# A change to a kernel

A Trainium2 kernel in raw Bass. Each change is traced through the code before it is run; then its result is given, and at the end why.

## The inputs

From the reference program:

~~~python
kernel_name = 'mk_metaformer_d4_conv_nhwc256_r4_afb31f'
~~~

The reference program's inputs, by name, type and shape:

~~~text
x: float32 [16, 16, 16, 64]
L0_conv_w1: float32 [64]
L0_conv_b1: float32 [1]
L0_conv_w2: float32 [64]
L0_conv_b2: float32 [1]
L0_conv_w3: float32 [64]
L0_conv_b3: float32 [1]
L0_ffn_attention_mask: float32 [8, 1, 1, 1024]
L0_ffn_wr: float32 [64, 1]
L0_ffn_br: float32 [1]
L0_ffn_w1: float32 [64, 256]
L0_ffn_b1: float32 [256]
L0_ffn_w2: float32 [256, 64]
L0_ffn_b2: float32 [64]
L1_conv_om_kernel: float32 [3, 3, 64, 27]
L1_conv_om_bias: float32 [27]
L1_conv_kernel: float32 [576, 64]
L1_conv_bias: float32 [64]
L1_ffn_gate_w: float32 [64, 8]
L1_ffn_gate_b: float32 [8]
L1_ffn_W1: float32 [8, 64, 128]
L1_ffn_b1: float32 [8, 128]
L1_ffn_W2: float32 [8, 128, 64]
L1_ffn_b2: float32 [8, 64]
L2_conv_W: float32 [64, 64]
L2_ffn_router_w: float32 [8, 64]
L2_ffn_w1: float32 [8, 64, 64]
L2_ffn_b1: float32 [8, 64]
L2_ffn_w2: float32 [8, 64, 64]
L2_ffn_b2: float32 [8, 64]
L3_conv_w: float32 [64, 64, 3, 3]
L3_conv_b: float32 [64]
L3_conv_u1: complex64 [64, 1, 1, 1]
L3_conv_u2: complex64 [1, 64, 1, 1]
L3_conv_u3: complex64 [1, 1, 3, 1]
L3_ffn_Wr: float32 [64, 8]
L3_ffn_br: float32 [8]
L3_ffn_ln_g: float32 [8, 64]
L3_ffn_ln_b: float32 [8, 64]
L3_ffn_W1: float32 [8, 64, 256]
L3_ffn_b1: float32 [8, 256]
L3_ffn_W2: float32 [8, 256, 64]
L3_ffn_b2: float32 [8, 64]
~~~

## The kernel

This version passes the check below. Parts that the changes do not touch are left out, as marked.

~~~python
from contextlib import ExitStack
import concourse.bass as bass
from concourse import mybir
F32 = mybir.dt.float32
F32R = mybir.dt.float32r
BF16 = mybir.dt.bfloat16
I32 = mybir.dt.int32
ALU = mybir.AluOpType
ACT = mybir.ActivationFunctionType
AX = mybir.AxisListType
P = 128
C = 64
IMG = 16
NT = 4
BLK = NT * P
PIX = IMG * IMG
E = 8
# ... lines 18 to 26 left out
MOE = {3: 8, 5: 4, 7: 16}
CHUNK0 = {1: 0, 3: 16, 5: 80, 7: 112}
MOE0 = {3: 0, 5: 8, 7: 16}
PAIRS = E // 2
PAIR0 = {3: 0, 5: 32, 7: 64}
STEP0 = {0: 0, 1: 4, 2: 8, 5: 16}
CREDIT = 2
PAIR_CREDIT = 4
def units_of(s):
    if s == 5:
        return [(c,) for c in range(MOE[s])]
    return [(c, c + 1) for c in range(0, MOE[s], 2)]
# ... lines 39 to 45 left out
def metaformer(nc, a, out):
    ctx = ExitStack()
    with ctx:
        def sb(name, shape, dt=F32):
            return ctx.enter_context(nc.sbuf_tensor(name, shape, dt))
        def sem(name):
            return ctx.enter_context(nc.semaphore(name))
        banks = ctx.enter_context(nc.psum_tensor("banks", [P, 8, 512], F32))
        bank = [banks[:, i, :] for i in range(8)]
# ... lines 55 to 57 left out
        VT = [sb(f"VT{u}", [C, BLK]) for u in range(2)]
        VS = [sb(f"VS{u}", [P, BLK], F32R) for u in range(2)]
# ... lines 60 to 81 left out
        before = sb("before", [P, 2, PIX])
# ... lines 83 to 100 left out
        Ex = view(scratch, 4 * BLK, (NT, PIX))
# ... lines 102 to 110 left out
        wrow = sb("wrow", [P, BLK])
# ... lines 112 to 116 left out
        tmp = sb("tmp", [P, NT, C])
        OMK = view(scratch, 0, (TAPS, 3 * TAPS))
        OMK_hi = sb("OMK_hi", [P, TAPS, 3 * TAPS], F32R)
        OMK_lo = sb("OMK_lo", [P, TAPS, 3 * TAPS], F32R)
        omb = sb("omb", [3 * TAPS, 1])
        omt = sb("omt", [3 * TAPS, BLK])
        KC = view(scratch, 256, (TAPS, C))
        KC_hi = sb("KC_hi", [P, TAPS * C], F32R)
        KC_lo = sb("KC_lo", [P, TAPS * C], F32R)
        kcb = sb("kcb", [P, 1])
        emask = sb("emask", [P, NT, TAPS])
        mask = sb("mask", [P, NT, TAPS])
        hats = sb("hats", [P, 2, NT * TAPS, IMG])
        rest = sb("rest", [P, 2, NT * TAPS, IMG])
        offs = sb("offs", [P, NT, 2 * TAPS])
        HB = [sb(f"HB{u}", [P, NT * TAPS, HAT], BF16) for u in range(2)]
        HT = sb("HT", [HAT, 2, 2, BLK], BF16)
        XR = sb("XR", [P, 3, BLK])
        S = view(scratch, 0, (3, 2, BLK))
        Z = [view(region, u * NT * TAPS * C, (NT, TAPS * C)) for u in range(2)]
        Wg = {3: sb("Wg3", [P, E]), 5: sb("Wg5", [P, E]), 7: sb("Wg7", [C, E])}
        bg = {3: sb("bg3", [P, E]), 7: sb("bg7", [P, E])}
        W1 = {1: view(region, 0, (2, P)), 3: view(region, 256, (E, P)), 5: view(region, 1280, (E // 2, P)),
              7: view(region, 1792, (2 * E, P))}
        W1_hi = {s: sb(f"W1_hi{s}", [P, W1[s].shape[1], P], F32R) for s in W1}
        W1_lo = {s: sb(f"W1_lo{s}", [P, W1[s].shape[1], P], F32R) for s in W1}
        W2 = {3: sb("W2_3", [P, E, C]), 5: sb("W2_5", [P, E // 2, 2 * C]), 7: sb("W2_7", [P, 2 * E, C])}
        b1 = {3: sb("b1_3", [P, E]), 5: sb("b1_5", [P, E // 2]), 7: sb("b1_7", [P, 2 * E])}
        b2 = {3: sb("b2_3", [P, PAIRS]), 5: sb("b2_5", [P, PAIRS]), 7: sb("b2_7", [P, PAIRS])}
        wgrow = sb("wgrow", [E, C])
        lng = sb("lng", [E, 2, C])
        lngT = sb("lngT", [P, 2, E])
        hid = view(scratch, 0, (4, BLK))
        lg = sb("lg", [P, NT, E])
        ex = sb("ex", [P, NT, E])
        mx = sb("mx", [P, NT])
        sc = sb("sc", [P, NT, E])
        oh1 = sb("oh1", [P, NT, E])
        oh2 = sb("oh2", [P, NT, E])
        l2 = sb("l2", [P, NT, E])
        zz = sb("zz", [P, NT])
        m2 = sb("m2", [P, NT])
        ex2 = sb("ex2", [P, NT])
        cwf = sb("cwf", [P, NT, E])
        cw = [sb(f"cw{u}", [P, NT, 2 * E], F32R) for u in range(2)]
        cwT = sb("cwT", [2 * E, BLK], F32R)
# ... lines 163 to 168 stand in the diff
        inv2 = [sb(f"inv2{u}", [P, NT]) for u in range(2)]
        relu = [view(region, 2 * BLK * u, (2, BLK)) for u in range(2)]
        sim = [view(region, 2 * BLK * (2 + u), (2, BLK)) for u in range(2)]
        tval = [sb(f"tval{u}", [P, NT, C]) for u in range(2)]
        Ko = sb("Ko", [C, C, TAPS])
        Ki = sb("Ki", [C, TAPS, C])
        Ki_hi = sb("Ki_hi", [P, TAPS, C], F32R)
        Ki_lo = sb("Ki_lo", [P, TAPS, C], F32R)
        c6b = sb("c6b", [P, C])
        ct = sb("ct", [C, BLK])
        ubc = sb("ubc", [P, 3, 2])
        va = sb("va", [C, 2])
        vb = sb("vb", [C, 2])
        vc = sb("vc", [P, 2, 3])
        dc = sb("dc", [P, 2, 2, 3])
        qv = sb("qv", [P, 2, TAPS])
        T1 = sb("T1", [C, 2, TAPS])
        U = sb("U", [C, 3, TAPS])
        msum = sb("msum", [P, 2 * TAPS + 4])
        Mm = sb("Mm", [P, 2, TAPS])
        cp = sb("cp", [P, 2, 2, TAPS])
        cs = sb("cs", [P, 2, TAPS])
        cs3 = sb("cs3", [P, 2, 3])
        sqv = sb("sqv", [P, 2, 2, 3])
        sq3 = sb("sq3", [P, 2, 3])
        bsq = sb("bsq", [C, 2])
        asq = sb("asq", [C, 2])
        au = sb("au", [C, 2])
        nsq = sb("nsq", [P, 4])
        nrm = sb("nrm", [P, 4])
        half = sb("half", [P, 4])
        minus1 = sb("minus1", [P, 1])
        scl = sb("scl", [P, 12])
        invsig = sb("invsig", [P, 1])
        x_loaded = sem("x_loaded")
        first_loaded = sem("first_loaded")
        w_loaded = sem("w_loaded")
        w2_zeroed = sem("w2_zeroed")
        vec_step = sem("vec_step")
        pool_step = sem("pool_step")
        consts_ready = sem("consts_ready")
        set_pe = sem("set_pe")
        set_vec = sem("set_vec")
        var_ready = sem("var_ready")
        rstd_ready = sem("rstd_ready")
        v_ready = sem("v_ready")
        v_turned = sem("v_turned")
        vt_ready = sem("vt_ready")
        var2_ready = sem("var2_ready")
        rstd2_ready = sem("rstd2_ready")
        xn_ready = sem("xn_ready")
        xn_turned = sem("xn_turned")
        xt_ready = sem("xt_ready")
        hi_ready = sem("hi_ready")
        vp_ready = sem("vp_ready")
        omt_psum = sem("omt_psum")
        omt_ready = sem("omt_ready")
        yt_ready = sem("yt_ready")
        y_turned = sem("y_turned")
        block_done = sem("block_done")
        a_rows = sem("a_rows")
        a_bias = sem("a_bias")
        a_exp = sem("a_exp")
        a_feat = sem("a_feat")
        a_gate = sem("a_gate")
        b_row = sem("b_row")
        h_psum = sem("h_psum")
        h_ready = sem("h_ready")
        l2_done = sem("l2_done")
        y_ready = sem("y_ready")
        logits_ready = sem("logits_ready")
        lg_ready = sem("lg_ready")
        ex_ready = sem("ex_ready")
        cw_ready = sem("cw_ready")
        cw_turned = sem("cw_turned")
        cwt_ready = sem("cwt_ready")
        wide_psum = sem("wide_psum")
# ... lines 246 to 251 stand in the diff
        dist_ready = sem("dist_ready")
        dist_abs = sem("dist_abs")
        hat_made = sem("hat_made")
        hb_ready = sem("hb_ready")
        hb_done = sem("hb_done")
        z_psum = sem("z_psum")
        z_copied = sem("z_copied")
        ht_psum = sem("ht_psum")
        ht_ready = sem("ht_ready")
        xr_psum = sem("xr_psum")
        xr_ready = sem("xr_ready")
        yr_psum = sem("yr_psum")
        s_ready = sem("s_ready")
        s_used = sem("s_used")
        e_psum = sem("e_psum")
        t_psum = sem("t_psum")
        relu_ready = sem("relu_ready")
        sim_ready = sem("sim_ready")
        tval_ready = sem("tval_ready")
        ch_req = sem("ch_req")
        ch_pe = sem("ch_pe")
        ch_act = sem("ch_act")
        sig_ready = sem("sig_ready")
        stored = sem("stored")
        x_v = a["x"].rearrange("b h w c -> (b h w) c").rearrange("(t p) c -> p t c", p=P)
        out_v = out.rearrange("b h w c -> (b h w) c").rearrange("(t p) c -> p t c", p=P)
        def row(ap):
            return ap.rearrange("(o n) -> o n", o=1)
        def col(ap):
            return ap.rearrange("(n o) -> n o", o=1)
        def bcast(ap, n):
            return row(ap).to_broadcast([n, ap.shape[0]])
        first_loads = [
            (gbias[:, 0:1], bcast(a["L0_conv_b1"], P)), (gbias[:, 1:2], bcast(a["L0_conv_b2"], P)),
            (gbias[:, 2:3], bcast(a["L0_conv_b3"], P)), (gbias[:, 3:4], bcast(a["L0_ffn_br"], P)),
            (Ko[:], a["L3_conv_w"].rearrange("o i h w -> o i (h w)")),
            (va[:], a["u1"]), (vb[:], a["u2"]),
            (ubc[:].rearrange("p h r -> p (h r)"), bcast(a["u3"].rearrange("h r -> (h r)"), P)),
        ]
        loads = [
            (W2b[:], a["L0_ffn_w2"].rearrange("(n p) c -> p n c", p=P)),
            (b1b[:], a["L0_ffn_b1"].rearrange("(n p) -> p n", p=P)), (b2b[:], row(a["L0_ffn_b2"])),
            (omb[:], col(a["L1_conv_om_bias"])),
            (bg[3][:], bcast(a["L1_ffn_gate_b"], P)),
            (W2[3][:], a["L1_ffn_W2"].rearrange("e h c -> h e c")),
            (b1[3][:], a["L1_ffn_b1"].rearrange("e h -> h e")),
# ... lines 298 to 339 left out
        def turned_hats(j):
            return bank[7][0:HAT, j * BLK // 2:(j + 1) * BLK // 2].bitcast(BF16)
# ... lines 342 to 357 left out
        def _(pool):
            steps = [0]
            def link(ins):
                steps[0] += 1
                ins.then_inc(pool_step, 1)
                pool.wait_ge(pool_step, steps[0])
# ... lines 364 to 478 left out
                sums = msum[:, 2 * TAPS:].rearrange("p (v r) -> p v r", r=2)
                add(nsq[:, 2:4], sums[:, :, 0], sums[:, :, 1])
                link(pool.tensor_tensor(nrm[:], nsq[:], half[:], ALU.pow))
                inverse(0, nrm[:, 0:1], None)
                inverse(1, nrm[:, 1:2], factor(0))
                mul(factor(3), factor(0), factor(1))
                mul(factor(4), factor(3), factor(0))
                inverse(5, nrm[:, 2:3], factor(4))
                mul(factor(6), factor(4), factor(5))
                mul(factor(7), factor(4), factor(6))
                inverse(8, nrm[:, 3:4], factor(7))
                mul(factor(9), factor(7), factor(8))
                mul(factor(10), factor(9), factor(6))
                pool.tensor_scalar(Mm[:].rearrange("p r k -> p (r k)"), msum[:, 0:2 * TAPS], factor(10), None, ALU.mult)
                pool.tensor_scalar(vc[:, 0], dc[:, 1, 0], factor(3), None, ALU.mult)
                pool.tensor_scalar(vc[:, 1], dc[:, 1, 1], factor(3), -1.0, ALU.mult, ALU.mult)
                link(pool.tensor_scalar(va[:], au[:], scl[0:C, 9:10], None, ALU.mult))
                pool.nop().then_inc(ch_req, 1)
            def rewind():
                pool.sem_clear(pool_step)
                steps[0] = 0
            pool.wait_ge(first_loaded, 16 * (2 + len(first_loads)))
            link(pool.tensor_scalar(vb[:, 1:2], vb[:, 1:2], -1.0, None, ALU.mult))
            link(pool.tensor_copy(vc[:], ubc[:].rearrange("p h r -> p r h")))
            pool.nop().then_inc(ch_req, 1)
            pool.wait_ge(ch_act, 2)
            link(pool.tensor_copy(Mm[:].rearrange("p r k -> p (r k)"), msum[:, 0:2 * TAPS]))
            rewind()
            def sigma():
                d_step()
                squares(1)
                link(pool.tensor_tensor(nrm[:, 0:1], nsq[:, 0:1], half[:, 0:1], ALU.pow))
                link(pool.tensor_scalar(factor(0), nrm[:, 0:1], 1e-12, None, ALU.add))
                link(pool.tensor_tensor(factor(1), nsq[:, 0:1], minus1[:], ALU.pow))
                pool.tensor_tensor(invsig[:], factor(0), factor(1), ALU.mult).then_inc(sig_ready, 1)
            def prep(b, s):
                if s == 8:
                    return
                pool.wait_ge(var_ready, b + (NB * s + 1))
                pool.tensor_tensor(rstd[:], vareps[:], neghalf[:], ALU.pow).then_inc(rstd_ready, 1)
                if s == 7:
                    pool.wait_ge(var2_ready, b + 1)
                    pool.tensor_tensor(rstd[:], vareps[:], neghalf[:], ALU.pow).then_inc(rstd2_ready, 1)
            def powers(m, s):
                pool.wait_ge(lg_ready, m + 1)
                if s == 3:
                    pool.tensor_tensor(ex[:].rearrange("p t e -> p (t e)"), euler[:],
# ... lines 526 to 531 stand in the diff
                    first_half = step is not None and (u == 0 or s == 2)
                    second_half = step is not None and (u == 1 or s == 2)
                    if s not in MOE and first_half:
                        seg1(step)
                    if s in (0, 1) and second_half:
                        seg3(step)
                    if u == 0:
                        prep(i * 2 + 2 - wrap, s_next)
                    elif not wrap:
                        prep(i * 2 + 3, s)
                    if s in MOE and first_half:
                        seg1(step)
                    if s in MOE and (u == 0 or not wrap):
# ... lines 545 to 555 stand in the diff
                prep(1, s)
                if s == 0:
                    front()
                    rewind()
                if s in MOE:
                    powers(MOE0[s], s)
                if s == 6:
                    sigma()
                trips(pool, s, body)
        @block.scalar
        def _(act):
            def copy_turned(dst, ready):
                for h in range(2):
                    ins = act.activation(dst.rearrange("c (m h n) -> c m h n", m=2, h=2)[:, :, h, :],
                                         bank[6][h * C:(h + 1) * C, 0:2 * P].rearrange("c (m n) -> c m n", m=2), ACT.Copy)
                ins.then_inc(ready, 1)
            def pad(b, s, u):
                act.wait_ge(vt_ready, b + (NB * s + 1))
                act.activation(VP[u][:, :, 1:IMG + 1, 1:IMG + 1],
                               VS[u][:].rearrange("c (m y x) -> c m y x", m=2, y=IMG), ACT.Copy).then_inc(vp_ready, 1)
            def prep_router(b, s, u):
                act.wait_ge(v_turned, b + (NB * s + 1 + CREDIT))
                if s in (4, 7):
                    copy_turned(VT[u][:], vt_ready)
            def prep(b, s, u, padded=True, routed=False):
                if not routed:
                    prep_router(b, s, u)
                if s == 7:
                    act.wait_ge(xn_turned, b + 1)
                if s in SPLIT0:
                    copy_turned(VS[u][0:C], hi_ready)
                if s in PADDED and padded:
                    pad(b, s, u)
            def slot1(n):
                act.wait_ge(ch_pe, n * 3 + 3)
                act.activation(T1[:], bank[6][0:C, 256:256 + 2 * TAPS].rearrange("p (k r) -> p r k", r=2),
                               ACT.Copy).then_inc(ch_act, 1)
            def slot2(n):
                act.wait_ge(ch_pe, n * 3 + 4)
                v = bank[6][0:C, 256:256 + 2 * TAPS].rearrange("p (k r) -> p r k", r=2)
                act.activation(U[:, 0, :], v[:, 1, :], ACT.Copy, scale=-1.0)
                act.activation(U[:, 1:3, :], v, ACT.Copy).then_inc(ch_act, 1)
            def slot3(n):
                act.wait_ge(ch_pe, n * 3 + 5)
                act.activation(msum[:], bank[6][:, 280:280 + 2 * TAPS + 4], ACT.Copy).then_inc(ch_act, 1)
            def prep_ahead(i, u, s, s_next, wrap):
                if u == 0 and s_next < 8:
                    prep(i * 2 + 2 - wrap, s_next, 0)
                elif u == 1 and not wrap:
                    prep(i * 2 + 3, s, 1)
            def gate_stage(i, s, s_next, wrap):
                for u in range(2):
                    b = i * 2 + u
                    act.wait_ge(a_bias, b + 1)
                    for t in range(NT):
                        ins = act.activation(Ex[:, t, :], bank[2 * u][:, (t // 2) * PIX:(t // 2 + 1) * PIX], ACT.Exp,
                                             bias=ebias[:, t:t + 1], scale=x1[:, t:t + 1],
# ... lines 613 to 620 left out
            def hidden(i, u, s, c, func, bias):
                per = 2 if s == 1 else MOE[s]
# ... lines 623 to 657 left out
            def ht_out(g, slot, taps):
                act.wait_ge(ht_psum, g + 1)
                act.activation(HT[:, slot, 0:taps, :].rearrange("r k n -> r (k n)"),
                               bank[7][0:HAT, 0:taps * BLK // 2].bitcast(BF16), ACT.Copy).then_inc(ht_ready, 1)
# ... lines 662 to 681 left out
            def deform_stage(i, s, s_next, wrap):
                for u in range(2):
# ... lines 684 to 706 left out
                    elif not wrap:
# ... lines 708 to 729 left out
            def gelus(i, u, s, unit):
                per = MOE[s]
# ... lines 732 to 740 left out
            def wide_out(p, j):
                act.wait_ge(wide_psum, p + 1)
                act.wait_ge(pair_used, p + 1)
                act.activation(cwide[:, j, :], bank[4][:, :], ACT.Copy).then_inc(wide_copied, 1)
            def expert_start(s):
                gelus(0, 0, s, units_of(s)[0])
                prep(1, s, 1)
                cw_out(MOE0[s])
            def expert_stage(i, s, s_next, wrap):
                units = units_of(s)
                for u in range(2):
                    m = i * 2 + (MOE0[s] + u)
                    p = i * (2 * PAIRS) + (PAIR0[s] + u * PAIRS)
                    more = u == 0 or not wrap
                    for q, unit in enumerate(units):
# ... lines 756 to 760 left out
                        elif more:
# ... lines 762 to 766 left out
                        if s == 7 and more and not (wrap and u == 0) and q == 5:
                            prep_router(i * 2 + (u + 2), s, u)
                    if u == 0 and s_next < 8:
                        prep(i * 2 + 2 - wrap, s_next, 0, routed=(s == 7))
                    elif u == 1 and not wrap:
                        prep(i * 2 + 3, s, 1, routed=(s == 7))
                    if more:
                        cw_out(m + 1)
            def similarities(m, u):
                for j in range(2):
                    act.wait_ge(e_psum, m + (j + 1))
                    act.activation(relu[u][:, j, :], bank[2 * u + j][:, :], ACT.Relu).then_inc(relu_ready, 1)
                act.wait_ge(relu_ready, m + 2)
                act.activation(sim[u].rearrange("p m n -> p (m n)"), relu[u].rearrange("p m n -> p (m n)"),
                               ACT.Square).then_inc(sim_ready, 1)
            def attention_stage(i, s, s_next, wrap):
                for u in range(2):
                    if u == 0 or not wrap:
                        similarities(i * 4 + 2 * (u + 1), 1 - u)
                    prep_ahead(i, u, s, s_next, wrap)
            def conv_stage(i, s, s_next, wrap):
                for u in range(2):
                    prep_ahead(i, u, s, s_next, wrap)
            act.preload_act_table(ACT.Exp)
            slot2(-1)
            act.wait_ge(ch_pe, 2)
            act.activation(msum[:, 0:2 * TAPS], bank[6][:, 280:280 + 2 * TAPS], ACT.Copy).then_inc(ch_act, 1)
            prep(0, 0, 0)
            prep(1, 0, 1)
            trips(act, 0, gate_stage)
            act.preload_act_table(ACT.Gelu_apprx_tanh)
            prep(1, 1, 1)
            trips(act, 1, topk_stage)
            act.preload_act_table(ACT.Exp)
            deform_start(2)
            trips(act, 2, deform_stage)
            act.preload_act_table(ACT.Gelu)
            for s, stage in enumerate((expert_stage, attention_stage, expert_stage, conv_stage, expert_stage), 3):
                if s in MOE:
                    expert_start(s)
                else:
                    prep(1, s, 1)
                if s == 4:
                    similarities(0, 0)
                trips(act, s, stage)
        @block.tensor
        def _(pe):
            pe.sem_inc(v_turned, CREDIT)
            pe.sem_inc(l2_done, 4)
            pe.sem_inc(s_used, 3)
            pe.wait_ge(consts_ready, 2)
            pe.wait_ge(first_loaded, 16 * (2 + len(first_loads)))
            for k in range(TAPS):
                ins = pe.transpose(bank[k // 8][0:C, (k % 8) * C:(k % 8 + 1) * C], Ko[:, :, k], ident[0:C, 0:C])
            ins.then_inc(set_pe, 1)
            def later_weights():
                pe.wait_ge(w_loaded, 16 * len(loads))
                pe.transpose(bank[2][0:C, 0:E], wgrow[:], ident[0:E, 0:E])
                for j in range(2):
                    ins = pe.transpose(bank[2][0:C, E * (j + 1):E * (j + 2)], lng[:, j, :], ident[0:E, 0:E])
                ins.then_inc(set_pe, 1)
                pe.wait_ge(set_vec, 2)
                for c in range(MOE[7]):
                    ins = pe.matmul(bank[3][:, c:c + 1], W1[7][0:C, c, :], lngT[0:C, 1, c // 2:c // 2 + 1],
                                    start=True, stop=True)
                ins.then_inc(set_pe, 1)
                pe.wait_ge(set_vec, 3)
            def times(weights, vec):
                for k in range(TAPS):
                    ins = pe.matmul(bank[6][0:C, 256 + 2 * k:258 + 2 * k], weights(k), vec[:], start=True, stop=True)
                ins.then_inc(ch_pe, 1)
            def contract(vec):
                m = bank[6][:, 280:280 + 2 * TAPS]
                pe.matmul(m, vec[:, 0:1].to_broadcast([C, P]), U[:, 0:2, :].rearrange("p r k -> p (r k)"),
                          start=True, stop=False)
                pe.matmul(m, vec[:, 1:2].to_broadcast([C, P]), U[:, 1:3, :].rearrange("p r k -> p (r k)"),
                          start=False, stop=True).then_inc(ch_pe, 1)
            def slot1(n):
                pe.wait_ge(ch_req, n * 3 + 1)
                pe.matmul(bank[6][:, 276:277], ones[0:C, 0:P], ones[0:C, 0:1], start=True, stop=True)
                times(lambda k: Ko[:, :, k], va)
            def slot2(n):
                pe.wait_ge(ch_act, n * 3 + 3)
                pe.wait_ge(ch_req, n * 3 + 2)
                pe.matmul(bank[6][:, 298:300], ones[0:C, 0:P], bsq[:], start=True, stop=True)
                times(lambda k: Ki[:, k, :], vb)
            def slot3(n):
                pe.wait_ge(ch_act, n * 3 + 4)
                pe.wait_ge(ch_req, n * 3 + 3)
                pe.matmul(bank[6][:, 300:302], ones[0:C, 0:P], asq[:], start=True, stop=True)
                contract(au)
            pe.wait_ge(set_vec, 1)
            pe.wait_ge(ch_req, 1)
            times(lambda k: Ki[:, k, :], vb)
            pe.wait_ge(ch_act, 1)
            contract(va)
            pe.wait_ge(ch_act, 2)
            def turn_v(b, s, u):
                if s or not isinstance(b, int) or b:
# ... lines 866 to 884 left out
            def prep_ahead(part, i, u, s, s_next, wrap):
                if u == 0 and s_next < 8:
                    part(i * 2 + 2 - wrap, s_next, 0)
                elif u == 1 and not wrap:
# ... lines 889 to 1007 left out
            def deform_stage(i, s, s_next, wrap):
                for u in range(2):
# ... lines 1010 to 1020 left out
                    def tap(k):
# ... lines 1022 to 1026 left out
                        elif k % 2:
                            pe.wait_ge(s_ready, n + (k - 1 + 1 + 3))
                        elif k == 2:
# ... lines 1030 to 1066 left out
                    elif not wrap:
# ... lines 1068 to 1098 left out
                    if not wrap:
                        pe.wait_ge(vp_ready, b + 3)
                        pe.wait_ge(z_copied, z + NT)
                        offsets(u)
                        pe.wait_ge(omt_ready, b + 3)
                    pe.wait_ge(yt_ready, b + 1)
                    turn_output(bank[1][:, PIX:2 * PIX])
                    if not wrap:
                        turn_offsets()
            def logits(m, s, u):
                for t in range(NT):
                    v = VT[u][:, t * P:(t + 1) * P] if s == 7 else tokens(u, t)
                    ins = pe.matmul(bank[7][:, E * t:E * (t + 1)], v, Wg[s][:], start=True, stop=True)
                ins.then_inc(logits_ready, 1)
            def first(i, u, s, unit):
                per = MOE[s]
                for c in unit:
                    n = i * (2 * per) + (CHUNK0[s] + u * per + c)
                    w = weight_of(s, c)
                    pe.wait_ge(h_ready, n + 1)
                    exact(bank[c % 2][:, :], W1_hi[s][:, w, :], W1_lo[s][:, w, :], u % 2).then_inc(h_psum, 1)
            def second(i, u, s, q):
                per, units = MOE[s], units_of(s)
                unit = units[q]
                j = pair_of(s, unit[0])
                p = i * (2 * PAIRS) + (PAIR0[s] + u * PAIRS + j)
                opens = q == 0 or pair_of(s, units[q - 1][0]) != j
                closes = q + 1 == len(units) or pair_of(s, units[q + 1][0]) != j
                pe.wait_ge(h_ready, i * (2 * per) + (CHUNK0[s] + u * per + unit[-1] + 1 + CREDIT))
                if opens:
                    pe.wait_ge(pair_used, p + (PAIR_CREDIT - 1))
                for c in unit:
                    w = weight_of(s, c)
                    h = c % 2
                    y = bank[2 + j % 2][:, :] if s == 5 else bank[2 + j % 2][h * C:(h + 1) * C, :]
                    ins = pe.matmul(y, W2[s][:, w, :], hid[:, c % 4, :], start=opens, stop=closes, skip_group_check=True)
                    ins.then_inc(l2_done, 1)
            def turn_cw(m, p, u):
                pe.wait_ge(cw_ready, m + 1)
                pe.wait_ge(wide_copied, p + 1)
                for t in range(NT):
                    ins = pe.transpose(bank[4][0:2 * E, t * P:(t + 1) * P], cw[u][:, t, :].bitcast(F32), ident[:])
                ins.then_inc(cw_turned, 1)
            def widen(m, p, j):
                if j == 0:
                    pe.wait_ge(cwt_ready, m + 1)
# ... lines 1145 to 1157 stand in the diff
                    pe.wait_ge(xt_ready, 1)
                else:
                    pe.wait_ge(vt_ready, NB * s + 1)
                first(0, 0, s, units_of(s)[0])
                pe.wait_ge(vt_ready, NB * s + 1)
                logits(MOE0[s], s, 0)
                prep(1, s, 1)
                turn_cw(MOE0[s], PAIR0[s], 0)
            def expert_stage(i, s, s_next, wrap):
                units = units_of(s)
                for u in range(2):
                    b = i * 2 + u
                    m = b + MOE0[s]
                    p = i * (2 * PAIRS) + (PAIR0[s] + u * PAIRS)
                    more = u == 0 or not wrap
                    for q, unit in enumerate(units):
                        j = pair_of(s, unit[0])
                        if q == 0 or pair_of(s, units[q - 1][0]) != j:
                            widen(m, p + j, j)
                        if q + 1 < len(units):
                            first(i, u, s, units[q + 1])
                        elif more:
                            if s == 7:
                                pe.wait_ge(xt_ready, b + 2)
                            first(i, u + 1, s, units[0])
                        if q == 0 and more:
                            pe.wait_ge(vt_ready, b + (NB * s + 2))
                            pe.wait_ge(lg_ready, m + 1)
                            logits(m + 1, s, 1 - u)
                        second(i, u, s, q)
                        if s in STEP0 and q == 0:
                            if not more:
                                pe.wait_ge(vt_ready, NB * (s + 1) + 1)
                            (slot1 if u == 0 else slot3)(i + STEP0[s])
                        if s in STEP0 and u == 0 and q == 2:
                            slot2(i + STEP0[s])
                        if s == 7 and q == 5:
                            prep_ahead(turn_v, i, u, s, s_next, wrap)
                    if s in STEP0:
                        pe.wait_ge(ch_act, i * 3 + (3 * STEP0[s] + (4 if u == 0 else 5)))
                    if s != 7:
                        prep_ahead(turn_v, i, u, s, s_next, wrap)
# ... lines 1200 to 1206 stand in the diff
                                    start=True, stop=True)
                ins.then_inc(t_psum, 1)
                for t in range(NT):
                    m = t // 2
                    ins = pe.matmul(bank[2 * u + m][:, (t % 2) * PIX:(t % 2 + 1) * PIX], VT[u][:, t * P:(t + 1) * P],
                                    VT[u][:, m * PIX:(m + 1) * PIX], start=True, stop=True)
                    if t % 2:
                        ins.then_inc(e_psum, 1)
            def attention_start(s):
                attention_products(0)
                prep(1, s, 1)
            def attention_stage(i, s, s_next, wrap):
                for u in range(2):
                    b = i * 2 + u
                    if u == 0 or not wrap:
                        pe.wait_ge(vt_ready, b + (NB * s + 2))
                        pe.wait_ge(tval_ready, b + 1)
                        pe.wait_ge(relu_ready, i * 4 + (2 * u + 2))
                        attention_products(1 - u)
                    pe.wait_ge(block_done, b + (NB * s + 1))
                    pe.wait_ge(sim_ready, b + 1)
                    pe.wait_ge(tval_ready, b + 1)
                    for t in range(NT):
                        m = t // 2
                        for j in range(2):
                            o = j * PIX + (t % 2) * P
                            ins = pe.matmul(bank[4 + u][:, t * C:(t + 1) * C], sim[u][:, m, o:o + P], tval[u][:, 2 * m + j, :],
                                            start=(j == 0), stop=(j == 1))
                    ins.then_inc(y_ready, 1)
                    prep_ahead(prep, i, u, s, s_next, wrap)
            def conv_stage(i, s, s_next, wrap):
                for u in range(2):
                    b = i * 2 + u
                    pe.wait_ge(vp_ready, b + (NB + 1))
                    pe.wait_ge(block_done, b + (NB * s + 1))
                    for k in range(TAPS):
                        for j, kernel in enumerate((Ki_hi, Ki_lo)):
                            ins = pe.matmul(bank[4 + u][0:C, :], kernel[:, k, :], window(u, slice(0, 2), k),
                                            start=(k == 0 and j == 0), stop=(k == TAPS - 1 and j == 1))
                    ins.then_inc(y_ready, 1)
                    prep_ahead(prep, i, u, s, s_next, wrap)
                    pe.wait_ge(yt_ready, b + (NB + 1))
                    pe.matmul(bank[2 + u][:, PIX:PIX + 1], ones[0:C, 0:P], ones[0:C, 0:1], start=True, stop=True)
                    for t in range(NT):
                        ins = pe.transpose(bank[2 + u][:, t * C:(t + 1) * C], ct[:, t * P:(t + 1) * P], ident[0:C, 0:C])
                    ins.then_inc(y_turned, 1)
            prep(0, 0, 0)
            for s, stage in enumerate((gate_stage, topk_stage, deform_stage, expert_stage, attention_stage,
# ... lines 1255 to 1259 left out
                elif s in MOE:
                    expert_start(s)
                elif s == 0:
                    gate_start(s)
                elif s == 4:
# ... lines 1265 to 1271 left out
        def _(vec):
# ... lines 1273 to 1278 left out
            def link(ins):
                mark(ins)
                settle()
            def rewind():
                if steps[0]:
                    settle()
                vec.sem_clear(vec_step)
                steps[0] = 0
            vec.sem_inc(block_done, CREDIT)
            vec.sem_inc(h_ready, CREDIT)
            vec.sem_inc(pair_used, PAIR_CREDIT)
            vec.sem_inc(wide_copied, 1)
            vec.sem_inc(s_ready, 3)
# ... lines 1292 to 1297 left out
            mark(vec.tensor_tensor(fold[:], ident[:, 0:C], ident[:, C:P], ALU.add))
# ... lines 1299 to 1311 left out
            rewind()
            def later_weights():
# ... lines 1314 to 1334 left out
                mark(vec.tensor_tensor(b1[7][:], b1[7][:], bank[3][:, 0:MOE[7]], ALU.add))
# ... lines 1336 to 1342 left out
                rewind()
# ... lines 1344 to 1380 left out
            def ahead(part, i, u, s, s_next, wrap):
                if u == 0 and s_next < 8:
                    b, s2 = i * 2 + 2 - wrap, s_next
                elif u == 1 and not wrap:
# ... lines 1385 to 1393 left out
            def gate_stage(i, s, s_next, wrap):
                for u in range(2):
# ... lines 1396 to 1431 left out
                    rewind()
            def topk_stage(i, s, s_next, wrap):
                for u in range(2):
# ... lines 1435 to 1462 left out
                    rewind()
# ... lines 1464 to 1495 left out
            def products(n, k, p):
# ... lines 1497 to 1499 left out
                xr = XR[:, k % 3, :].rearrange("p (o n) -> p o n", o=1).to_broadcast([P, 2, BLK])
                vec.tensor_tensor(S[:, k % 3], pair(p), xr, ALU.mult).then_inc(s_ready, 1)
            def deform_start(s):
# ... lines 1503 to 1510 left out
                rewind()
            def deform_stage(i, s, s_next, wrap):
                for u in range(2):
# ... lines 1514 to 1548 left out
                    rewind()
# ... lines 1550 to 1573 left out
                link(vec.tensor_tensor(oh2[:], sc[:], wide(mx[:]), ALU.is_equal))
            def weigh(m, s, u):
                vec.wait_ge(ex_ready, m + 1)
                if s == 3:
                    mark(vec.tensor_reduce(zz[:], ex[:], AX.X, ALU.add))
                    link(vec.tensor_tensor(oh1[:], oh1[:], oh2[:], ALU.add))
                    mark(vec.reciprocal(zz[:], zz[:]))
                    link(vec.tensor_tensor(oh1[:], oh1[:], ex[:], ALU.mult))
                else:
                    mark(vec.tensor_scalar(zz[:], ex2[:], 1.0, None, ALU.add))
                    link(vec.tensor_tensor(oh2[:], oh2[:], wide(ex2[:]), ALU.mult))
                    mark(vec.reciprocal(zz[:], zz[:]))
                    link(vec.tensor_tensor(oh1[:], oh1[:], oh2[:], ALU.add))
                link(vec.tensor_tensor(cwf[:], oh1[:], wide(zz[:]), ALU.mult))
                link(vec.tensor_copy(cw[u][:, :, 0:E], cwf[:]))
                vec.tensor_tensor(cw[u][:, :, E:2 * E], cwf[:], cw[u][:, :, 0:E].bitcast(F32), ALU.subtract).then_inc(cw_ready, 1)
            def weight(i, j, s, u):
                per = MOE[s]
                last = max(c for c in range(per) if pair_of(s, c) == j)
                p = i * (2 * PAIRS) + (PAIR0[s] + u * PAIRS + j)
                vec.wait_ge(l2_done, i * (2 * per) + (CHUNK0[s] + u * per + last + 1 + 4))
                vec.wait_ge(wide_copied, p + 2)
                vec.scalar_tensor_tensor(weighted[:, u, j, :], bank[2 + j % 2][:, :], b2[s][:, j:j + 1], cwide[:, j, :],
                                         ALU.add, ALU.mult).then_inc(pair_used, 1)
            def expert_start(s):
                prep_stats(1, s)
                choose(MOE0[s], s)
                prep_norm(1, s, 1)
                weigh(MOE0[s], s, 0)
                prep_split(1, s, 1)
                rewind()
            def expert_stage(i, s, s_next, wrap):
                for u in range(2):
                    b = i * 2 + u
                    m = b + MOE0[s]
                    more = u == 0 or not wrap
                    ahead(prep_stats, i, u, s, s_next, wrap)
                    weight(i, 0, s, u)
                    if more:
                        choose(m + 1, s)
                    if s == 5:
                        link(vec.tensor_tensor(xblock(b), xblock(b), V[u][:], ALU.add))
                    weight(i, 1, s, u)
                    ahead(prep_norm, i, u, s, s_next, wrap)
                    weight(i, 2, s, u)
                    if more:
                        weigh(m + 1, s, 1 - u)
                    weight(i, 3, s, u)
                    ahead(prep_split, i, u, s, s_next, wrap)
                    vec.wait_ge(out_psum, m + 1)
                    vec.tensor_tensor(xblock(b), xblock(b), bank[5][:, 0:NT * C].rearrange("p (t c) -> p t c", t=NT),
                                      ALU.add).then_inc(block_done, 1)
                    rewind()
                    vec.wait_ge(block_done, b + (NB * s + 1 + CREDIT))
            def attention_values(b, u):
                link(vec.tensor_tensor(tmp[:], V[u][:], V[u][:], ALU.mult))
                link(vec.tensor_reduce(ssq[:], tmp[:], AX.X, ALU.add))
                link(vec.tensor_scalar(ssq[:], ssq[:], 1e-12, None, ALU.max))
                link(vec.reciprocal(inv2[u][:], ssq[:]))
                vec.wait_ge(t_psum, b + 1)
                vec.tensor_tensor(tval[u][:], bank[7][:, 256:512].rearrange("p (t c) -> p t c", t=NT), scale_of(u),
                                  ALU.mult).then_inc(tval_ready, 1)
            def scale_of(u):
                return inv2[u][:].rearrange("p (t o) -> p t o", o=1).to_broadcast([P, NT, C])
            def attention_stage(i, s, s_next, wrap):
                for u in range(2):
                    b = i * 2 + u
                    ahead(prep_stats, i, u, s, s_next, wrap)
                    if u == 0 or not wrap:
                        attention_values(b + 1, 1 - u)
                    ahead(prep_norm, i, u, s, s_next, wrap)
                    vec.wait_ge(y_ready, b + 1)
                    link(vec.tensor_tensor(tmp[:], bank[4 + u][:, 0:256].rearrange("p (t c) -> p t c", t=NT), scale_of(u), ALU.mult))
                    vec.tensor_tensor(xblock(b), xblock(b), tmp[:], ALU.add).then_inc(block_done, 1)
                    ahead(prep_split, i, u, s, s_next, wrap)
                    rewind()
                    vec.wait_ge(block_done, b + (NB * s + 1 + CREDIT))
            def conv_stage(i, s, s_next, wrap):
                for u in range(2):
                    b = i * 2 + u
                    ahead(prep_stats, i, u, s, s_next, wrap)
                    link(vec.tensor_tensor(tmp[:], xblock(b), c6b[:].rearrange("p (o c) -> p o c", o=1).to_broadcast([P, NT, C]),
                                           ALU.add))
                    ahead(prep_norm, i, u, s, s_next, wrap)
                    ahead(prep_split, i, u, s, s_next, wrap)
                    vec.wait_ge(y_ready, b + (NB + 1))
                    vec.tensor_copy(ct[:], bank[4 + u][0:C, :]).then_inc(yt_ready, 1)
                    vec.wait_ge(sig_ready, 1)
                    vec.wait_ge(y_turned, b + (NB + 1))
                    vec.scalar_tensor_tensor(xblock(b), bank[2 + u][:, 0:PIX].rearrange("p (t c) -> p t c", t=NT),
                                             invsig[:, 0:1], tmp[:], ALU.mult, ALU.add).then_inc(block_done, 1)
                    rewind()
                    vec.wait_ge(block_done, b + (NB * s + 1 + CREDIT))
            prep_stats(0, 0)
            prep_norm(0, 0, 0)
            prep_split(0, 0, 0)
            rewind()
            for s, stage in enumerate((gate_stage, topk_stage, deform_stage, expert_stage, attention_stage,
                                       expert_stage, conv_stage, expert_stage)):
                if s == 2:
                    deform_start(s)
                elif s in MOE:
                    expert_start(s)
                else:
# ... lines 1678 to 1684 left out
                    rewind()
# ... lines 1686 to 1708 left out
~~~

## The check

Each version is built for the chip and then run in the instruction-level simulator with its race detector on. The run must end, and the outputs must be finite and agree with the reference within bounds. A version can fail by a data race, a semaphore race, a deadlock, NaN or inf, wrong values, a read of memory that it has not written, or a refusal by the build. The simulator fills memory that was never written with NaN and refuses most reads of bytes that still belong to an earlier tile.

## Change 1, to the kernel above

~~~diff
--- before.py
+++ after.py
@@ -163,6 +163,7 @@
         select = sb("select", [2 * E, PAIRS, P], F32R)
         cwide = sb("cwide", [P, PAIRS, BLK])
         weighted = sb("weighted", [P, 2, PAIRS, BLK])
+        summed = sb("summed", [P, 2, BLK])
         fold = sb("fold", [P, C])
         We = sb("We", [C, C])
         ssq = sb("ssq", [P, NT])
@@ -246,6 +247,7 @@
         wide_copied = sem("wide_copied")
         pair_used = sem("pair_used")
         out_psum = sem("out_psum")
+        sum_ready = sem("sum_ready")
         om_ready = sem("om_ready")
         emask_ready = sem("emask_ready")
         hat_ready = sem("hat_ready")
@@ -526,6 +528,15 @@
                                        lg[:].rearrange("p t e -> p (t e)"), ALU.pow).then_inc(ex_ready, 1)
                 else:
                     pool.tensor_tensor(ex2[:], euler[:, 0:NT], m2[:], ALU.pow).then_inc(ex_ready, 1)
+            def sum_pairs(i, s, u):
+                p = i * (2 * PAIRS) + (PAIR0[s] + u * PAIRS + PAIR_CREDIT)
+                m = i * 2 + (MOE0[s] + u)
+                for h in range(2):
+                    pool.wait_ge(pair_used, p + 2 * (h + 1))
+                    if h == 0:
+                        pool.wait_ge(out_psum, m)
+                    link(pool.tensor_tensor(summed[:, h], weighted[:, u, 2 * h, :], weighted[:, u, 2 * h + 1, :], ALU.add))
+                pool.tensor_tensor(summed[:, 0], summed[:, 0], summed[:, 1], ALU.add).then_inc(sum_ready, 1)
             def body(i, s, s_next, wrap):
                 for u in range(2):
                     step = None if s not in STEP0 else i * 2 + (STEP0[s] + u) if s == 2 else i + STEP0[s]
@@ -545,11 +556,15 @@
                         powers(i * 2 + (MOE0[s] + u + 1), s)
                     if first_half:
                         seg2(step)
+                    if s in MOE:
+                        sum_pairs(i, s, u)
                     if s not in (0, 1) and second_half:
                         seg3(step)
                     if second_half:
                         if not (s == 5 and wrap):
                             front()
+                        rewind()
+                    elif s in (3, 7):
                         rewind()
             prep(0, 0)
             for s in range(8):
@@ -1145,13 +1160,12 @@
                 else:
                     pe.wait_ge(wide_copied, p + 1)
                 pe.matmul(bank[4][:, :], select[:, j, :], cwT[:], start=True, stop=True).then_inc(wide_psum, 1)
-            def turn_back(b, p, s, u):
-                pe.wait_ge(pair_used, p + (PAIRS + PAIR_CREDIT))
+            def turn_back(b, m, s, u):
+                pe.wait_ge(sum_ready, m + 1)
                 pe.wait_ge(block_done, b + (NB * s + CREDIT))
                 for t in range(NT):
-                    for j in range(PAIRS):
-                        ins = pe.matmul(bank[5][:, t * C:(t + 1) * C], weighted[:, u, j, t * P:(t + 1) * P], fold[:],
-                                        start=(j == 0), stop=(j == PAIRS - 1))
+                    ins = pe.matmul(bank[5][:, t * C:(t + 1) * C], summed[:, 0, t * P:(t + 1) * P], fold[:],
+                                    start=True, stop=True)
                 ins.then_inc(out_psum, 1)
             def expert_start(s):
                 if s == 7:
@@ -1200,7 +1214,7 @@
                     prep_ahead(turn_xn, i, u, s, s_next, wrap)
                     if more:
                         turn_cw(m + 1, p + PAIRS, 1 - u)
-                    turn_back(b, p, s, u)
+                    turn_back(b, m, s, u)
             def attention_products(u):
                 for t in range(NT):
                     ins = pe.matmul(bank[7][:, 256 + t * C:256 + (t + 1) * C], VT[u][:, t * P:(t + 1) * P], We[:],
~~~

### Trace

1. The diff, hunk by hunk.
   - New SBUF buffer `summed`, [P, 2, BLK] in fp32, 4096 bytes per partition.
   - New semaphore `sum_ready`.
   - New Pool function `sum_pairs`. It reads `weighted`, writes `summed`, waits on `pair_used` and `out_psum`, uses `link` (`pool_step`), and increments `sum_ready`.
   - In the Pool `body`, `sum_pairs` is called for s in MOE, and a `rewind()` is added for s in (3, 7).
   - PE `turn_back` takes m and waits on `sum_ready`. It makes one matmul per t into bank 5 in place of four, and drops its `pair_used` wait.
   - The call of `turn_back` passes m.

2. Pool reads of `weighted`. VectorE opens with `vec.sem_inc(pair_used, PAIR_CREDIT)`, which is 4, and each `weight` adds 1. For s=3, i=0, u=0, p = 4: h=0 waits for 6 (pairs 0 and 1) and h=1 waits for 8 (pairs 2 and 3). For s=5, i=1, u=1, p = 8+32+4+4 = 48. Before that block 44 pairs have run, giving 48, so 50 and 52 are the right values. For s=7, i=3, u=1, p = 24+64+4+4 = 96, and the last wait is 100 = 4+96. The counts close.

3. Can `summed` be overwritten while PE reads it? Before h=0 Pool waits `pool.wait_ge(out_psum, m)`. `turn_back` increments `out_psum` once per block on its last matmul, and matmuls complete in program order by the Trainium skill's TensorE page. With m=0 nothing precedes. With m=9, nine blocks have been folded. The write of `summed[:, 1]` follows the same wait, and the earlier final add that read it raised `sum_ready`, which PE awaited before `out_psum`. Closed.

4. Can VectorE overwrite `weighted[:, u]` under Pool? VectorE ends each block with `vec.wait_ge(out_psum, m + 1)`, which follows `sum_ready` m+1, which follows both linked adds. Closed. The final add reads both halves after `link` has waited for each writer. It works in place with identical access patterns.

5. PE operands: `summed[:, 0, t*P:(t+1)*P]` is [128,128] fp32 and `fold` is [128,64] fp32. Each output is 64 columns of bank 5, written by one `start=True` matmul. Four such matmuls clear bits in the same bank, but none accumulates. The bank's previous reader is still covered by `block_done, b + (NB * s + CREDIT)`. The removed `pair_used` wait is implied by `sum_ready`, since Pool waited for all four pairs. `second` also keeps its own `pair_used` wait for banks 2 and 3. Pool touches SBUF only. Space growth is small and the total cannot be formed.

6. Does the new Pool order make a cycle in stage 5? At u=0 Pool runs seg1, powers, seg2, then `sum_pairs`. PE issues slot1 at q=0 and slot2 at q=2, both before `turn_back`. PE waits `ch_act` for slot2 only, so seg2 needs nothing behind `turn_back`. At u=1 the sum precedes seg3, and slot3 is issued at q=0 without needing seg3. The bodies of seg1 and seg2 and the start of seg3 are left out; the printed waits show no cycle.

7. `pool_step` around the new links. `link` bakes the Python count into `pool.wait_ge(pool_step, steps[0])`, and `rewind` clears both. Stage 3 enters after stage 2's rewinds, so its waits are 1 and 2 for each u, and both are cleared. Stage 5 accumulates over u=0 and u=1 and rewinds at u=1, where `second_half` holds; it entered at zero. Both are periodic.

8. What does stage 7 enter with? At s=6 the setup runs `sigma()`. After `squares(1)` it makes three links (`nrm`, `factor(0)`, `factor(1)`), then an unlinked multiply, with no `rewind()`. In the stage 6 body `step` is None, since 6 is not in STEP0. Thus `second_half` is false, and `elif s in (3, 7)` is false too. Then `prep(1, 7)` and `powers(16, 7)` neither link nor rewind. Stage 7 is therefore traced from count K, with K at least 3, and the semaphore also holds K. Previously stage 7 had no Pool links, so this leftover was harmless.

9. Is the trip loop rolled? The body of `trips` is left out. However, `turn_v` tests `not isinstance(b, int)`, and b is computed as `i * 2 + 2 - wrap`. That makes i a run-time value in some emitted trips, and clearing a step semaphore per trip only has a purpose there. The counts (32 pairs per stage, 8 per trip) give four trips, the wrapping one being specialised.

10. The rolled stage 7 body by hand.
    - Trace: u=0 bakes waits K+1 and K+2, then rewinds. u=1 bakes 1 and 2, then rewinds.
    - Trip 0: `pool_step` goes K to K+1 to K+2 and passes. It is cleared, u=1 reaches 2, and it is cleared again.
    - Trip 1, u=0: `pool_step` is 0 and the first linked add makes it 1. The baked wait is at least 4, and only Pool's own links raise this semaphore. Pool never proceeds.
    - `sum_ready` stays short, PE stops in `turn_back`, VectorE stops at `out_psum`, and the stores cannot finish.

    The new rewind in stage 7 is what resets the hardware count away from the baked base.

11. Weighing. The data ordering of `summed`, `weighted` and banks 2, 3 and 5 holds. The one fault is the leftover count from `sigma()`, baked into the repeated body of stage 7. It is met on every schedule at the second trip if that body is rolled, as the `isinstance` test indicates. Only full unrolling, or a separately emitted first trip, would escape it. The forecast is a hang in the last stage.

Verdict before the run: it deadlocks (chance of passing: 8 in 100).

### Result

The version deadlocked.

~~~text
DeadlockException: Deadlock detected!
simulate(): machine quiescent with 5 timeline(s) still parked — deadlock:
  Core 0: PL waits for an instruction of its own.
  The program has branches, so an instruction said to be still to come may never run.
  Core 0: PL is stuck at I-1755 (RegisterAlu, just before kernel.py:538): pool_step (Sem105) is 1 and must be >= 13. PL I-1752 (TensorTensor, kernel.py:538) adds 1 on each pass of its loop, and PL is stuck in that loop at I-1755; 7 more instructions would add to it.
  Core 0: ACT is stuck at I-3062 (EventSemaphore, just before kernel.py:759): wide_psum (Sem142) is 76 and must be >= 77. PE I-5764 (Matmult, kernel.py:1162) adds 1 on each pass of its loop, and PE is stuck in that loop at I-5926; 15 more instructions would add to it.
  Core 0: DVE is stuck at I-9591 (FusedRegOps, just before kernel.py:1638): out_psum (Sem145) is 18 and must be >= 19. PE I-5930 (Matmult, kernel.py:1167) adds 1 on each pass of its loop, and PE is stuck in that loop at I-5926; 3 more instructions would add to it.
  Core 0: PE is stuck at I-5926 (EventSemaphore, just before kernel.py:1167): sum_ready (Sem146) is 18 and must be >= 19. PL I-1759 (TensorTensor, kernel.py:539) adds 1 on each pass of its loop, and PL is stuck in that loop at I-1755; 3 more instructions would add to it.
  Core 0: SP is stuck at I-9436 (FusedRegOps, just before kernel.py:357): block_done (Sem125) is 60 and must be >= 61. DVE I-9175 (TensorTensor, kernel.py:1638) adds 1 on each pass of its loop, and DVE is stuck in that loop at I-9591; 3 more instructions would add to it.
~~~

## Trying a fix

Steps 8 and 10 found it. Pool's "1 and must be >= 13" at kernel.py:538 fixes K at 12, left by `sigma()`. `sum_ready` and `out_psum` at 18 put the stop in stage 7's second trip. The repair makes stage 7 enter at zero: the count is cleared after `sigma()`, its source.

~~~diff
--- before.py
+++ after.py
@@ -577,4 +577,5 @@
                 if s == 6:
                     sigma()
+                    rewind()
                 trips(pool, s, body)
         @block.scalar
~~~

The new `rewind()` clears the semaphore and the Python count together, after the last link of `sigma()` has waited; its final multiply raises only `sig_ready`. Stage 6 shows no link, so every u of stage 7 bakes waits 1 and 2 from zero on each trip. The other printed entries to linked stages already start at zero. No buffer or semaphore is added. The remaining risk is an ordering fault in the later trips of stage 7, which the hang hid, and that looks small. Chance of passing: 92 in 100.

The patched version passed the check.

The run confirms that a zero count at stage 7's entry lets every trip finish, with no ordering fault behind the hang in the simulator; the patched version was not run on a chip. It cures the fault: the Python count and `pool_step` now agree. It gives up no overlap and no part of the change. A `rewind()` just before `trips(pool, s, body)` for stage 7 would clear the same count.

## Why change 1 failed

`link` fixes its wait from the Python count when the program is built, so a loop body that ends by clearing `pool_step`, with no clear before its first link, repeats correctly only if the count is zero at loop entry. Three of the leftover links are printed in `sigma`; the rest are likely in `d_step` and `squares(1)`, whose bodies are left out. Before the change stage 7 had no Pool link. A chip would hang too: by the code, the emitted wait can never be met in the second trip (not run).

The trace in hindsight. The forecast was right, by the right cause: steps 8 and 10 hold, and the first wait of 13 is within the trace's "at least 4". The patched version's pass bears them out.

Step 6 is false in "PE waits `ch_act` for slot2 only". PE's `slot3` waits `n * 3 + 4`, and `expert_stage` waits on `ch_act` in both halves after the unit loop, ahead of `turn_back`. The deadlock is not there, since stage 5 completed.

Step 9 inferred a rolled loop from `isinstance` with `trips` left out; the message's "on each pass of its loop" settles it. Step 6 also rested on the left-out bodies of seg1 and seg2 and the left-out start of seg3. Step 3's ordering through `out_psum` holds in the code, and the patched version passed with that wait unchanged.

To carry over. When a change adds the first counted waits and a counter clear to a rolled loop, check that the build-time count and the semaphore are both zero at loop entry, or are both cleared in the body before its first counted wait. Include one-off code in earlier stages whose leftover count never used to matter.
